# A change to a kernel

A Trainium2 kernel in raw Bass. Each change is traced through the code before it is run; then its result is given, and at the end why.

## The inputs

From the reference program:

~~~python
kernel_name = 'mk_adaln_ffn_d2_seqx_r8_b0f2a8'
~~~

The reference program's inputs, by name, type and shape:

~~~text
x: float32 [128, 32, 512]
itok_B_0_15: int32 [128]
itok_B_0_30: int32 [128]
L0_cond_weights: float32 [16, 32, 32]
L0_ffn_W_base: float32 [512, 512]
L0_ffn_b_base: float32 [512]
L0_ffn_enc0: float32 [32, 512]
L0_ffn_enc1: float32 [8, 512]
L0_ffn_coefs0: float32 [3, 512, 32]
L0_ffn_coefs1: float32 [3, 512, 8]
L0_ffn_mask0: bool [3, 512, 32]
L0_ffn_mask1: bool [3, 512, 8]
L1_cond_weights: float32 [32, 32, 32]
L1_ffn_kernel: bool [512, 512]
L1_ffn_scale: float32 []
~~~

## The kernel

This version passes the check below.

~~~python
from contextlib import ExitStack
import numpy as np
import concourse.bass as bass
from concourse import mybir
from concourse.bass import IndirectOffsetOnAxis
P = 128
SAMPLES, C, T = 128, 32, 512
PER_TILE = P // C
TILES = SAMPLES // PER_TILE
CHUNKS = T // P
KINDS0, KINDS1 = 16, 32
EXPERTS, R0, R1 = 3, 32, 8
R = R0 + R1
HALF = T // 2
QUARTER = T // 4 + 1
ENC_LOW = P // 2
SCALING = 16.0 / 32.0
LAYERS = 2
RING = 4
PAIR = 2
TURNS = TILES // RING
def fourier_basis():
    t = np.arange(QUARTER, dtype=np.float64)
    f = np.empty((T, QUARTER), np.float64)
    f[0] = 1.0 / np.sqrt(T)
    for k in range(1, (T - 1) // 2 + 1):
        angle = 2.0 * np.pi * ((k * t) % T) / T
        f[2 * k - 1] = np.sqrt(2.0 / T) * np.cos(angle)
        f[2 * k] = np.sqrt(2.0 / T) * np.sin(angle)
    f[T - 1] = np.where(t % 2 == 0, 1.0, -1.0) / np.sqrt(T)
    return np.ascontiguousarray(f.reshape(P, CHUNKS, QUARTER).astype(np.float32))
def build(nc, x, x_t, kinds_in, mix0, w_base, b_base, enc, coefs, masks,
          mix1, sign_bits, scale, basis, out):
    f32, f32r, u8 = mybir.dt.float32, mybir.dt.float32r, mybir.dt.uint8
    i32, u32 = mybir.dt.int32, mybir.dt.uint32
    ALU, ACT = mybir.AluOpType, mybir.ActivationFunctionType
    bf16 = mybir.dt.bfloat16
    x_tiles = x.rearrange("(n s) c t -> n (s c) t", s=PER_TILE)
    xt_tiles = x_t
    out_tiles = out.rearrange("(n s) c t -> n (s c) t", s=PER_TILE)
    mix_rows = [mix.rearrange("k c d -> (k c) d") for mix in (mix0, mix1)]
    ctx = ExitStack()
    with ctx:
        def sb(name, shape, dt):
            return ctx.enter_context(nc.sbuf_tensor(name, shape, dt))
        def bank(name):
            return ctx.enter_context(nc.psum_tensor(name, [P, T], f32))
        def sem(name):
            return ctx.enter_context(nc.semaphore(name))
        kinds = sb("kinds", [P, TILES, LAYERS], i32)
        channel = sb("channel", [P, 1], i32)
        partition = sb("partition", [P, 1], i32)
        row_of = sb("row_of", [P, TILES, LAYERS], i32)
        row_now = sb("row_now", [P, RING, LAYERS], i32)
        gathered = sb("gathered", [P, RING, LAYERS, C], f32)
        mix0_parts = sb("mix0_parts", [P, RING, 2, C], f32r)
        blocks0 = sb("blocks0", [P, RING, 2, P], f32r)
        blocks1 = sb("blocks1", [P, RING, P], f32)
        idle = sb("idle", [P, T], bf16)
        w_sb = sb("w_sb", [P, CHUNKS, T], f32)
        basis_sb = sb("basis_sb", [P, CHUNKS, QUARTER], f32)
        coefs_sb = sb("coefs_sb", [P, EXPERTS, CHUNKS, R], f32)
        masks_sb = sb("masks_sb", [P, EXPERTS, CHUNKS, R], u8)
        masked = sb("masked", [P, EXPERTS, CHUNKS, R], f32)
        pair = sb("pair", [P, CHUNKS, R], f32)
        decode = sb("decode", [P, CHUNKS + 2, 2, ENC_LOW], f32)
        enc_sb = sb("enc_sb", [P, T], f32)
        enc_parts = sb("enc_parts", [P, T], f32r)
        constant2 = sb("constant2", [P, 1], f32)
        sines = sb("sines", [P, 2, QUARTER], f32)
        spectrum = sb("spectrum", [P, T], f32)
        spectrum_high = sb("spectrum_high", [P, T], f32r)
        spectrum_low = sb("spectrum_low", [P, T], f32r)
        bits_sb = sb("bits_sb", [P, CHUNKS, T], u8)
        a_high = sb("a_high", [P, CHUNKS, T], f32r)
        a_low = sb("a_low", [P, CHUNKS, T], f32r)
        b_sign = sb("b_sign", [P, CHUNKS, T], f32r)
        ident = sb("ident", [P, P], f32)
        bias = sb("bias", [P, T], f32)
        scale_sb = sb("scale_sb", [P, 1], f32)
        warm = sb("warm", [P, 1], f32)
        x_in = sb("x_in", [P, RING, T], f32)
        xt_in = sb("xt_in", [P, RING, T], f32)
        x1 = sb("x1", [P, RING, T], f32)
        xt_high = sb("xt_high", [P, PAIR, T], f32r)
        xt_low = sb("xt_low", [P, PAIR, T], f32r)
        z_high = sb("z_high", [P, PAIR, T], f32r)
        z_low = sb("z_low", [P, PAIR, T], f32r)
        y_high = sb("y_high", [P, PAIR, T], f32r)
        y_low = sb("y_low", [P, PAIR, T], f32r)
        z_ps = [bank(f"z_ps{k}") for k in range(PAIR)]
        f0_ps, f1_ps = bank("f0_ps"), bank("f1_ps")
        a_ps = [bank(f"a_ps{k}") for k in range(CHUNKS)]
        y_ps = a_ps[2:4]
        halves = [slice(half * T // 2, (half + 1) * T // 2) for half in range(2)]
        end_ps = [a_ps[half][:, 0:T // 2] for half in range(2)]
        sine_ps = [sums[:, 0:QUARTER] for sums in (z_ps)]
        cosine_ps = [sums[:, 0:QUARTER] for sums in (f1_ps, f0_ps)]
        kinds_loaded, partition_ready, channel_ready, row_of_ready = (
            sem("kinds_loaded"), sem("partition_ready"), sem("channel_ready"), sem("row_of_ready"))
        blocks_zero, idle_zero = sem("blocks_zero"), sem("idle_zero")
        w_loaded = [sem(f"w_loaded{half}") for half in range(2)]
        basis_loaded = sem("basis_loaded")
        coefs_loaded, masks_loaded = sem("coefs_loaded"), sem("masks_loaded")
        enc_loaded, bits_loaded, bias_loaded, scale_loaded = (
            sem("enc_loaded"), sem("bits_loaded"), sem("bias_loaded"), sem("scale_loaded"))
        ident_zero, ident_ready = sem("ident_zero"), sem("ident_ready")
        masked_ready, pair_ready, decode_ready = sem("masked_ready"), sem("pair_ready"), sem("decode_ready")
        enc_zero, decode_zero = sem("enc_zero"), sem("decode_zero")
        negated, sines_done, cosines_done, sines_ready = (
            sem("negated"), sem("sines_done"), sem("cosines_done"), sem("sines_ready"))
        constant_ready, quarters_ready = sem("constant_ready"), sem("quarters_ready")
        enc_high_ready, enc_low_ready = sem("enc_high_ready"), sem("enc_low_ready")
        spectrum_high_ready, spectrum_low_ready = sem("spectrum_high_ready"), sem("spectrum_low_ready")
        a_done, a_high_ready, a_low_ready, b_ready = sem("a_done"), sem("a_high_ready"), sem("a_low_ready"), sem("b_ready")
        x_loaded = [sem(f"x_loaded{s}") for s in range(RING)]
        xt_loaded = [sem(f"xt_loaded{s}") for s in range(RING)]
        stored = [sem(f"stored{s}") for s in range(RING)]
        rows_gathered = [sem(f"rows_gathered{s}") for s in range(RING)]
        rows_named, mix_high_ready, mix_low_ready, expanded = (
            sem("rows_named"), sem("mix_high_ready"), sem("mix_low_ready"), sem("expanded"))
        ended, biased = sem("ended"), sem("biased")
        xt_high_ready, xt_low_ready, fed0 = sem("xt_high_ready"), sem("xt_low_ready"), sem("fed0")
        z_high_ready, z_low_ready, mixed0, x1_ready = (
            sem("z_high_ready"), sem("z_low_ready"), sem("mixed0"), sem("x1_ready"))
        mixed1, y_high_ready, y_low_ready, fed1, out_ready = (
            sem("mixed1"), sem("y_high_ready"), sem("y_low_ready"), sem("fed1"), sem("out_ready"))
        block = ctx.enter_context(nc.Block())
        def load_w(queue, half):
            part = slice(2 * half, 2 * half + 2)
            queue.dma_start(w_sb[:, part, :], w_base.rearrange("(c p) d -> p c d", p=P)[:, part, :]).then_inc(w_loaded[half], 16)
        @block.sync
        def _(sp):
            sp.dma_start(coefs_sb[:, :, :, :], coefs).then_inc(coefs_loaded, 16)
            sp.dma_start(basis_sb[:, :, :], basis).then_inc(basis_loaded, 16)
            load_w(sp, 0)
            sp.dma_start(xt_in[:, 1, :], xt_tiles[1]).then_inc(xt_loaded[1], 16)
            sp.dma_start(bias[:, :], b_base.partition_broadcast(P)).then_inc(bias_loaded, 16)
            sp.dma_start(x_in[:, 0, :], x_tiles[0]).then_inc(x_loaded[0], 16)
            sp.dma_start(xt_in[:, 2, :], xt_tiles[2]).then_inc(xt_loaded[2], 16)
            sp.dma_start(bits_sb[:, :, :], sign_bits.rearrange("(c p) f -> p c f", p=P)).then_inc(bits_loaded, 16)
            sp.dma_start(scale_sb[:, :], scale.partition_broadcast(P)).then_inc(scale_loaded, 16)
            for slot in range(1, RING):
                sp.dma_start(x_in[:, slot, :], x_tiles[slot]).then_inc(x_loaded[slot], 16)
            sp.dma_start(xt_in[:, 3, :], xt_tiles[3]).then_inc(xt_loaded[3], 16)
            def load(tile, slot):
                sp.wait_ge(xt_low_ready, tile - RING + 1)
                sp.dma_start(xt_in[:, slot, :], xt_tiles[bass.ds(tile, 1)].rearrange("a p t -> (a p) t")
                             ).then_inc(xt_loaded[slot], 16)
                sp.wait_ge(biased, tile - RING + 1)
                sp.dma_start(x_in[:, slot, :], x_tiles[bass.ds(tile, 1)].rearrange("a p t -> (a p) t")
                             ).then_inc(x_loaded[slot], 16)
            def store(tile, slot):
                sp.wait_ge(out_ready, tile + 1)
                sp.dma_start(out_tiles[bass.ds(tile, 1)].rearrange("a p t -> (a p) t"), x1[:, slot, :]
                             ).then_inc(stored[slot], 16)
            with sp.Fori(0, TURNS - 1) as turn:
                for u in range(RING):
                    load(turn * RING + u + RING, u)
                    store(turn * RING + u, u)
            for tile in range(TILES - RING, TILES - 1):
                store(tile, tile % RING)
            for half, columns in enumerate(halves):
                sp.wait_ge(out_ready, TILES + half)
                sp.dma_start(out_tiles[TILES - 1][:, columns], x1[:, (TILES - 1) % RING, columns]).then_inc(ended, 16)
            for slot in range(RING):
                sp.wait_ge(stored[slot], 16 * len(range(slot, TILES - 1, RING)))
            sp.wait_ge(ended, 32)
        @block.gpsimd
        def _(pool):
            nc.gpsimd.memset(enc_sb[:, :], 0.0).then_inc(enc_zero, 1)
            nc.gpsimd.iota(partition[:, :], pattern=[[0, 1]], base=0, channel_multiplier=1).then_inc(partition_ready, 1)
            nc.gpsimd.memset(ident[:, :], 0.0).then_inc(ident_zero, 1)
            pool.wait_ge(ident_zero, 1)
            nc.gpsimd.affine_select(out=ident[:, :], in_=ident[:, :], compare_op=ALU.not_equal, fill=1.0, base=0,
                                    pattern=[[-1, P]], channel_multiplier=1).then_inc(ident_ready, 1)
            nc.gpsimd.memset(blocks0[:, :, :, :].bitcast(f32), 0.0).then_inc(blocks_zero, 1)
            def gather(rows, slot):
                for layer in range(LAYERS):
                    nc.gpsimd.indirect_dma_start(gathered[:, slot, layer, :], None, mix_rows[layer],
                                                 IndirectOffsetOnAxis(rows[:, layer:layer + 1].bitcast(u32), 0)
                                                 ).then_inc(rows_gathered[slot], 16)
            def add_bias(slot, turn):
                pool.wait_ge(x_loaded[slot], 16 * turn + 16)
                nc.gpsimd.tensor_tensor(out=x1[:, slot, :], in0=x_in[:, slot, :], in1=bias[:, :],
                                        op=ALU.add).then_inc(biased, 1)
            def name_rows(tile, slot):
                nc.gpsimd.tensor_copy(row_now[:, slot, :], row_of[:, bass.ds(tile, 1), :].rearrange("p a l -> p (a l)")
                                      ).then_inc(rows_named, 1)
            def prepare(tile, slot, turn, recycled=True, more=True, bias_too=True):
                if more:
                    pool.wait_ge(expanded, 2 * PER_TILE * (tile + 1))
                    name_rows(tile + RING, slot)
                    pool.wait_ge(rows_named, tile + 1)
                if recycled:
                    pool.wait_ge(stored[slot], 16 * turn)
                if bias_too:
                    add_bias(slot, turn)
                if more:
                    gather(row_now[:, slot, :], slot)
            pool.wait_ge(row_of_ready, 1)
            gather(row_of[:, 0, :], 0)
            gather(row_of[:, 1, :], 1)
            pool.wait_ge(bias_loaded, 16)
            add_bias(0, 0)
            gather(row_of[:, 2, :], 2)
            add_bias(1, 0)
            gather(row_of[:, 3, :], 3)
            for slot in range(RING):
                prepare(slot, slot, 0, recycled=False, bias_too=(slot >= 2))
            with pool.Fori(1, TURNS - 1) as turn:
                for slot in range(RING):
                    prepare(turn * RING + slot, slot, turn)
            for tile in range((TURNS - 1) * RING, TILES):
                prepare(tile, tile % RING, tile // RING, more=(tile + RING < TILES))
        @block.scalar
        def _(act):
            act.dma_start(masks_sb[:, :, :, :], masks).then_inc(masks_loaded, 16)
            act.dma_start(kinds[:, :, :], kinds_in).then_inc(kinds_loaded, 16)
            act.wait_ge(enc_zero, 1)
            for first in (0, ENC_LOW):
                act.dma_start(enc_sb[first:first + R, :], enc).then_inc(enc_loaded, 16)
            load_w(act, 1)
            act.dma_start(xt_in[:, 0, :], xt_tiles[0]).then_inc(xt_loaded[0], 16)
            act.wait_ge(idle_zero, 1)
            nc.scalar.activation(warm[:, :], idle[:, 0:1], ACT.Copy)
            def split_mix(slot, turn):
                act.wait_ge(rows_gathered[slot], 16 * LAYERS * (turn + 1))
                nc.scalar.activation(mix0_parts[:, slot, 0, :], gathered[:, slot, 0, :], ACT.Copy).then_inc(mix_high_ready, 1)
            def expand1(slot, tile, recycled=True):
                if recycled:
                    act.wait_ge(mixed1, tile - RING + 1)
                for j in range(PER_TILE):
                    part = slice(j * C, (j + 1) * C)
                    nc.scalar.activation(blocks1[part, slot, part], gathered[part, slot, 1, :], ACT.Copy).then_inc(expanded, 1)
            def expand0(slot, tile):
                act.wait_ge(mix_low_ready, tile + 1)
                for j in range(PER_TILE):
                    part = slice(j * C, (j + 1) * C)
                    nc.scalar.activation(blocks0[part, slot, :, part], mix0_parts[part, slot, :, :].bitcast(f32),
                                         ACT.Copy).then_inc(expanded, 1)
            def high_xt(tile, slot, turn, recycled=True):
                act.wait_ge(xt_loaded[slot], 16 * turn + 16)
                if recycled:
                    act.wait_ge(fed0, tile - 1)
                nc.scalar.activation(xt_high[:, slot % PAIR, :], xt_in[:, slot, :], ACT.Copy).then_inc(xt_high_ready, 1)
            def high_z(tile, slot, recycled=True):
                act.wait_ge(fed0, tile + 1)
                if recycled:
                    act.wait_ge(mixed0, tile - 1)
                nc.scalar.activation(z_high[:, slot % PAIR, :], z_ps[slot % PAIR][:, :], ACT.Copy).then_inc(z_high_ready, 1)
            def high_y(tile, slot, recycled=True):
                act.wait_ge(mixed1, tile + 1)
                if recycled:
                    act.wait_ge(fed1, tile - 1)
                nc.scalar.activation(y_high[:, slot % PAIR, :], y_ps[slot % PAIR][:, :], ACT.Copy).then_inc(y_high_ready, 1)
            def spectrum_side(half):
                act.wait_ge(quarters_ready, 2 * half + 2)
                nc.scalar.activation(spectrum_high[:, halves[half]], spectrum[:, halves[half]], ACT.Copy, scale=SCALING
                                     ).then_inc(spectrum_high_ready, 1)
            for n in range(2):
                act.wait_ge(sines_done, n + 1)
                nc.scalar.activation(sines[:, n, :], sine_ps[n], ACT.Copy).then_inc(sines_ready, 1)
            act.wait_ge(enc_loaded, 32)
            nc.scalar.activation(enc_parts[:, :], enc_sb[:, :], ACT.Copy).then_inc(enc_high_ready, 1)
            spectrum_side(0)
            spectrum_side(1)
            high_xt(0, 0, 0, recycled=False)
            for k in range(CHUNKS):
                act.wait_ge(a_done, k + 1)
                nc.scalar.activation(a_high[:, k, :], a_ps[k][:, :], ACT.Copy).then_inc(a_high_ready, 1)
            high_xt(1, 1, 0, recycled=False)
            split_mix(0, 0)
            act.wait_ge(blocks_zero, 2)
            expand1(0, 0, recycled=False)
            high_z(0, 0, recycled=False)
            expand0(0, 0)
            high_xt(2, 2, 0)
            split_mix(1, 0)
            high_z(1, 1, recycled=False)
            expand1(1, 1, recycled=False)
            expand0(1, 1)
            def step(tile, u, turn, early=False, new=True):
                high_y(tile, u, recycled=not early or u >= PAIR)
                split_mix((u + 2) % RING, turn + (u + 2) // RING)
                if new:
                    high_xt(tile + 3, (u + 3) % RING, turn + (u + 3) // RING)
                high_z(tile + 2, (u + 2) % RING)
                expand1((u + 2) % RING, tile + 2, recycled=not early or u >= 2)
                expand0((u + 2) % RING, tile + 2)
            for u in range(RING):
                step(u, u, 0, early=True)
            with act.Fori(1, TURNS - 1) as turn:
                for u in range(RING):
                    step(turn * RING + u, u, turn)
            step(TILES - 4, 0, TURNS - 1)
            step(TILES - 3, 1, TURNS - 1, new=False)
            high_y(TILES - 2, 2)
            high_y(TILES - 1, 3)
        @block.vector
        def _(dve):
            nc.vector.memset(idle[:, :], 0.0).then_inc(idle_zero, 1)
            nc.vector.memset(decode[:, :, :, :], 0.0).then_inc(decode_zero, 1)
            nc.vector.memset(blocks1[:, :, :], 0.0).then_inc(blocks_zero, 1)
            dve.wait_ge(partition_ready, 1)
            nc.vector.tensor_scalar(channel[:, :], partition[:, :], C - 1, None, ALU.bitwise_and).then_inc(channel_ready, 1)
            dve.wait_ge(coefs_loaded, 16)
            dve.wait_ge(masks_loaded, 16)
            nc.vector.tensor_tensor(out=masked[:, :, :, :], in0=coefs_sb[:, :, :, :], in1=masks_sb[:, :, :, :], op=ALU.mult).then_inc(masked_ready, 1)
            dve.wait_ge(masked_ready, 1)
            nc.vector.tensor_tensor(out=pair[:, :, :], in0=masked[:, 0, :, :], in1=masked[:, 1, :, :], op=ALU.add).then_inc(pair_ready, 1)
            dve.wait_ge(pair_ready, 1)
            dve.wait_ge(decode_zero, 1)
            for copy in range(2):
                nc.vector.tensor_tensor(out=decode[:, 0:CHUNKS, copy, 0:R], in0=pair[:, :, :], in1=masked[:, 2, :, :], op=ALU.add).then_inc(decode_ready, 1)
            dve.wait_ge(decode_ready, 2)
            nc.vector.tensor_scalar(decode[:, CHUNKS:, :, 0:R], decode[:, 1:3, :, 0:R], -1.0, None, ALU.mult).then_inc(negated, 1)
            dve.wait_ge(channel_ready, 1)
            dve.wait_ge(kinds_loaded, 16)
            nc.vector.tensor_scalar(row_of[:, :, :], kinds[:, :, :], float(C), channel[:, :], ALU.mult, ALU.add).then_inc(row_of_ready, 1)
            def low_xt(tile, slot, recycled=True):
                dve.wait_ge(xt_high_ready, tile + 1)
                if recycled:
                    dve.wait_ge(fed0, tile - 1)
                nc.vector.tensor_tensor(out=xt_low[:, slot % PAIR, :], in0=xt_in[:, slot, :],
                                        in1=xt_high[:, slot % PAIR, :].bitcast(f32), op=ALU.subtract).then_inc(xt_low_ready, 1)
            def low_mix(tile, slot):
                dve.wait_ge(mix_high_ready, tile + 1)
                nc.vector.tensor_tensor(out=mix0_parts[:, slot, 1, :], in0=gathered[:, slot, 0, :],
                                        in1=mix0_parts[:, slot, 0, :].bitcast(f32), op=ALU.subtract).then_inc(mix_low_ready, 1)
            dve.wait_ge(sines_ready, 1)
            nc.vector.tensor_scalar(constant2[:, :], sines[:, 0, 0:1], 2.0, None, ALU.mult).then_inc(constant_ready, 1)
            dve.wait_ge(constant_ready, 1)
            dve.wait_ge(cosines_done, 1)
            nc.vector.tensor_tensor(out=spectrum[:, 0:QUARTER], in0=cosine_ps[0], in1=sines[:, 0, :], op=ALU.add).then_inc(quarters_ready, 1)
            dve.wait_ge(cosines_done, 2)
            dve.wait_ge(sines_ready, 2)
            nc.vector.scalar_tensor_tensor(out=spectrum[:, HALF:QUARTER - 1:-1], in0=cosine_ps[1][:, 0:QUARTER - 1], scalar=constant2[:, :],
                                           in1=sines[:, 1, 0:QUARTER - 1], op0=ALU.add, op1=ALU.subtract).then_inc(quarters_ready, 1)
            nc.vector.tensor_tensor(out=spectrum[:, HALF + 1:HALF + QUARTER], in0=cosine_ps[1][:, 1:QUARTER], in1=sines[:, 1, 1:QUARTER],
                                    op=ALU.add).then_inc(quarters_ready, 1)
            nc.vector.scalar_tensor_tensor(out=spectrum[:, T - 1:HALF + QUARTER - 1:-1], in0=cosine_ps[0][:, 1:QUARTER - 1], scalar=constant2[:, :],
                                           in1=sines[:, 0, 1:QUARTER - 1], op0=ALU.add, op1=ALU.subtract).then_inc(quarters_ready, 1)
            dve.wait_ge(enc_high_ready, 1)
            nc.vector.tensor_tensor(out=enc_parts[ENC_LOW:, :], in0=enc_sb[ENC_LOW:, :], in1=enc_parts[ENC_LOW:, :].bitcast(f32),
                                    op=ALU.subtract).then_inc(enc_low_ready, 1)
            for half, columns in enumerate(halves):
                dve.wait_ge(spectrum_high_ready, half + 1)
                nc.vector.scalar_tensor_tensor(out=spectrum_low[:, columns], in0=spectrum[:, columns], scalar=SCALING,
                                               in1=spectrum_high[:, columns].bitcast(f32), op0=ALU.mult, op1=ALU.subtract
                                               ).then_inc(spectrum_low_ready, 1)
            def low_z(tile, slot, recycled=True):
                dve.wait_ge(z_high_ready, tile + 1)
                if recycled:
                    dve.wait_ge(mixed0, tile - 1)
                nc.vector.tensor_tensor(out=z_low[:, slot % PAIR, :], in0=z_ps[slot % PAIR][:, :],
                                        in1=z_high[:, slot % PAIR, :].bitcast(f32), op=ALU.subtract).then_inc(z_low_ready, 1)
            def low_y(tile, slot, recycled=True):
                dve.wait_ge(y_high_ready, tile + 1)
                if recycled:
                    dve.wait_ge(fed1, tile - 1)
                nc.vector.tensor_tensor(out=y_low[:, slot % PAIR, :], in0=y_ps[slot % PAIR][:, :],
                                        in1=y_high[:, slot % PAIR, :].bitcast(f32), op=ALU.subtract).then_inc(y_low_ready, 1)
            def residual0(tile, slot):
                dve.wait_ge(biased, tile + 1)
                dve.wait_ge(mixed0, tile + 1)
                nc.vector.tensor_tensor(out=x1[:, slot, :], in0=f0_ps[:, :], in1=x1[:, slot, :],
                                        op=ALU.add).then_inc(x1_ready, 1)
            def residual1(tile, slot):
                dve.wait_ge(fed1, tile + 1)
                nc.vector.scalar_tensor_tensor(out=x1[:, slot, :], in0=f1_ps[:, :], scalar=scale_sb[:, 0:1],
                                               in1=x1[:, slot, :], op0=ALU.mult, op1=ALU.add).then_inc(out_ready, 1)
            for k in range(CHUNKS):
                if k == 2:
                    low_xt(0, 0, recycled=False)
                dve.wait_ge(a_high_ready, k + 1)
                nc.vector.tensor_tensor(out=a_low[:, k, :], in0=a_ps[k][:, :], in1=a_high[:, k, :].bitcast(f32),
                                        op=ALU.subtract).then_inc(a_low_ready, 1)
            low_xt(1, 1, recycled=False)
            low_mix(0, 0)
            dve.wait_ge(bits_loaded, 16)
            nc.vector.tensor_scalar(b_sign[:, :, :], bits_sb[:, :, :], 2.0, -1.0, ALU.mult, ALU.add).then_inc(b_ready, 1)
            low_z(0, 0, recycled=False)
            low_xt(2, 2)
            low_mix(1, 1)
            low_z(1, 1, recycled=False)
            residual0(0, 0)
            dve.wait_ge(scale_loaded, 16)
            def step(tile, u, early=False, new=True):
                low_y(tile, u, recycled=not early or u >= PAIR)
                low_mix(tile + 2, (u + 2) % RING)
                if new:
                    low_xt(tile + 3, (u + 3) % RING)
                low_z(tile + 2, (u + 2) % RING)
                residual1(tile, u)
                residual0(tile + 1, (u + 1) % RING)
            for u in range(RING):
                step(u, u, early=True)
            with dve.Fori(1, TURNS - 1) as turn:
                for u in range(RING):
                    step(turn * RING + u, u)
            step(TILES - 4, 0)
            step(TILES - 3, 1, new=False)
            residual0(TILES - 1, 3)
            low_y(TILES - 2, 2)
            low_y(TILES - 1, 3)
            residual1(TILES - 2, 2)
            for half, columns in enumerate(halves):
                dve.wait_ge(fed1, TILES + half)
                nc.vector.scalar_tensor_tensor(out=x1[:, (TILES - 1) % RING, columns], in0=end_ps[half], scalar=scale_sb[:, 0:1],
                                               in1=x1[:, (TILES - 1) % RING, columns], op0=ALU.mult, op1=ALU.add).then_inc(out_ready, 1)
        @block.tensor
        def _(pe):
            pe.wait_ge(idle_zero, 1)
            def warm_up(count):
                for _ in range(count):
                    nc.tensor.matmul(f0_ps[:, :], idle[:, 0:P], idle[:, :], start=True, stop=True)
            def turn_w(half):
                pe.wait_ge(w_loaded[half], 16)
                for k in range(CHUNKS):
                    for c in (2 * half, 2 * half + 1):
                        nc.tensor.matmul(a_ps[k][:, c * P:(c + 1) * P], w_sb[:, c, k * P:(k + 1) * P], ident[:, :],
                                         start=(c == 0), stop=False, is_transpose=True, skip_group_check=True)
            warm_up(13)
            pe.wait_ge(decode_ready, 2)
            pe.wait_ge(basis_loaded, 16)
            def of_basis(to, first, second):
                nc.tensor.matmul(to, decode[:, first, :, :], basis_sb[:, first, :], start=True, stop=False)
                return nc.tensor.matmul(to, decode[:, second, :, :], basis_sb[:, (1, 2)[second - CHUNKS] if second >= CHUNKS else second, :],
                                        start=False, stop=True)
            of_basis(sine_ps[0], 0, 2).then_inc(sines_done, 1)
            pe.wait_ge(negated, 1)
            of_basis(sine_ps[1], 0, 5).then_inc(sines_done, 1)
            of_basis(cosine_ps[0], 3, 1).then_inc(cosines_done, 1)
            of_basis(cosine_ps[1], 3, 4).then_inc(cosines_done, 1)
            pe.wait_ge(ident_ready, 1)
            turn_w(0)
            turn_w(1)
            pe.wait_ge(enc_low_ready, 1)
            for k in range(CHUNKS):
                rows = slice(k * P, (k + 1) * P)
                for n, columns in enumerate(halves if k == 0 else [slice(0, T)]):
                    if k == 0:
                        pe.wait_ge(spectrum_high_ready, n + 1)
                    nc.tensor.matmul(a_ps[k][:, columns], enc_parts[:, rows], spectrum_high[:, columns],
                                     start=False, stop=False, skip_group_check=True)
                for n, columns in enumerate(halves if k == 0 else [slice(0, T)]):
                    if k == 0:
                        pe.wait_ge(spectrum_low_ready, n + 1)
                    last = nc.tensor.matmul(a_ps[k][:, columns], enc_parts[0:ENC_LOW, rows], spectrum_low[0:ENC_LOW, columns],
                                            start=False, stop=True, skip_group_check=True)
                last.then_inc(a_done, 1)
            def feed0_begin(tile, slot, early=False, first=False):
                pe.wait_ge(xt_high_ready, tile + 1)
                if not early:
                    pe.wait_ge(z_low_ready, tile - 1)
                for k in (0, 1):
                    if first:
                        pe.wait_ge(a_low_ready, k + 1)
                    for a in (a_high, a_low):
                        nc.tensor.matmul(z_ps[slot % PAIR][:, :], xt_high[:, slot % PAIR, k * P:(k + 1) * P], a[:, k, :],
                                         start=(k == 0 and a is a_high), stop=False)
                pe.wait_ge(xt_low_ready, tile + 1)
                for k in (0, 1):
                    nc.tensor.matmul(z_ps[slot % PAIR][:, :], xt_low[:, slot % PAIR, k * P:(k + 1) * P], a_high[:, k, :],
                                     start=False, stop=False)
            def feed0_end(slot, first=False):
                for k in (2, 3):
                    if first:
                        pe.wait_ge(a_low_ready, k + 1)
                    nc.tensor.matmul(z_ps[slot % PAIR][:, :], xt_low[:, slot % PAIR, k * P:(k + 1) * P], a_high[:, k, :],
                                     start=False, stop=False)
                    for a in (a_high, a_low):
                        last = nc.tensor.matmul(z_ps[slot % PAIR][:, :], xt_high[:, slot % PAIR, k * P:(k + 1) * P], a[:, k, :],
                                                start=False, stop=(k == 3 and a is a_low))
                last.then_inc(fed0, 1)
            def mix0(tile, slot, first=False):
                pe.wait_ge(expanded, 2 * PER_TILE * (tile + 1))
                pe.wait_ge(z_high_ready, tile + 1)
                if not first:
                    pe.wait_ge(x1_ready, tile)
                for part in range(2):
                    nc.tensor.matmul(f0_ps[:, :], blocks0[:, slot, part, :], z_high[:, slot % PAIR, :],
                                     start=(part == 0), stop=False)
                pe.wait_ge(z_low_ready, tile + 1)
                nc.tensor.matmul(f0_ps[:, :], blocks0[:, slot, 0, :], z_low[:, slot % PAIR, :],
                                 start=False, stop=True).then_inc(mixed0, 1)
            def mix1(tile, slot, early=False):
                pe.wait_ge(x1_ready, tile + 1)
                if not early:
                    pe.wait_ge(y_low_ready, tile - 1)
                for k in range(CHUNKS):
                    last = nc.tensor.matmul(y_ps[slot % PAIR][:, k * P:(k + 1) * P], x1[:, slot, k * P:(k + 1) * P],
                                            blocks1[:, slot, :], start=True, stop=True)
                last.then_inc(mixed1, 1)
            def feed1(tile, slot, to=f1_ps[:, :], columns=slice(0, T)):
                pe.wait_ge(y_high_ready, tile + 1)
                for k in range(CHUNKS):
                    nc.tensor.matmul(to, y_high[:, slot % PAIR, k * P:(k + 1) * P], b_sign[:, k, columns],
                                     start=(k == 0), stop=False)
                pe.wait_ge(y_low_ready, tile + 1)
                for k in range(CHUNKS):
                    last = nc.tensor.matmul(to, y_low[:, slot % PAIR, k * P:(k + 1) * P], b_sign[:, k, columns],
                                            start=False, stop=(k == CHUNKS - 1))
                last.then_inc(fed1, 1)
            feed0_begin(0, 0, early=True, first=True)
            feed0_end(0, first=True)
            feed0_begin(1, 1, early=True)
            feed0_end(1)
            mix0(0, 0, first=True)
            def step(tile, u, early=False):
                feed0_begin(tile + 2, (u + 2) % RING)
                mix1(tile, u, early=early)
                feed0_end((u + 2) % RING)
                if early and u == 0:
                    pe.wait_ge(b_ready, 1)
                else:
                    pe.wait_ge(out_ready, tile)
                feed1(tile, u)
                mix0(tile + 1, (u + 1) % RING)
            for u in range(RING):
                step(u, u, early=(u < PAIR))
            with pe.Fori(1, TURNS - 1) as turn:
                for u in range(RING):
                    step(turn * RING + u, u)
            step(TILES - 4, 0)
            step(TILES - 3, 1)
            mix0(TILES - 1, 3)
            mix1(TILES - 2, 2)
            mix1(TILES - 1, 3)
            pe.wait_ge(out_ready, TILES - 2)
            feed1(TILES - 2, 2)
            for half in range(2):
                feed1(TILES - 1, 3, end_ps[half], halves[half])
INPUTS = ["x", "x_t", "kinds", "L0_cond_weights", "L0_ffn_W_base", "L0_ffn_b_base", "enc", "coefs", "masks",
          "L1_cond_weights", "L1_ffn_kernel", "L1_ffn_scale"]
def by_partition(per_rank0, per_rank1):
    both = np.concatenate([np.asarray(per_rank0), np.asarray(per_rank1)], axis=2)
    return both.reshape(EXPERTS, P, CHUNKS, R).transpose(1, 0, 2, 3)
def kinds_by_partition(kind0, kind1):
    both = np.stack([np.asarray(k).reshape(TILES, PER_TILE) for k in (kind0, kind1)], axis=2)
    return np.repeat(both.transpose(1, 0, 2), C, axis=0)
def kernel(**inputs):
    import concourse.bacc as bacc
    from concourse.bass_utils import run_bass_kernel_spmd
    nc = bacc.Bacc("TRN2", target_bir_lowering=False, num_devices=1)
    inputs["x_t"] = np.asarray(inputs["x"]).reshape(TILES, P, CHUNKS, P).transpose(0, 3, 2, 1).reshape(TILES, P, T)
    inputs["kinds"] = kinds_by_partition(inputs["itok_B_0_15"], inputs["itok_B_0_30"])
    inputs["enc"] = np.concatenate([inputs["L0_ffn_enc0"], inputs["L0_ffn_enc1"]])
    inputs["coefs"] = by_partition(inputs["L0_ffn_coefs0"], inputs["L0_ffn_coefs1"])
    inputs["masks"] = by_partition(inputs["L0_ffn_mask0"], inputs["L0_ffn_mask1"])
    arrays = {name: np.ascontiguousarray(inputs[name]) for name in INPUTS}
    arrays["fourier_basis"] = fourier_basis()
    args = [nc.dram_tensor(f"in_{name}", a.shape, mybir.dt.from_np(a.dtype), kind="ExternalInput").ap()
            for name, a in arrays.items()]
    out = nc.dram_tensor("out_x", (SAMPLES, C, T), mybir.dt.float32, kind="ExternalOutput").ap()
    build(nc, *args, out)
    result = run_bass_kernel_spmd(nc, [{f"in_{name}": a for name, a in arrays.items()}], core_ids=[0])
    return result.results[0]["out_x"]
~~~

## The check

Each version is built for the chip and then run in the instruction-level simulator with its race detector on. The run must end, and the outputs must be finite and agree with the reference within bounds. A version can fail by a data race, a semaphore race, a deadlock, NaN or inf, wrong values, a read of memory that it has not written, or a refusal by the build. The simulator fills memory that was never written with NaN and refuses most reads of bytes that still belong to an earlier tile. The race detector takes semaphore waits and drains, with what follows from them, as order. Queue order serves between TensorE's matmuls and transposes, except in the row-tile case below; on another engine it does not order a compute instruction's write after an earlier compute instruction's read, whatever the distance. It also counts as data races, when nothing orders them, two engines on one PSUM bank and 32-partition quadrant, reads included; two matmuls from different row tiles of one tiling mode into one bank and quadrant; and two Pool instructions in which different Q7 cores both read or both write the same 16 partitions, the cores being counted from each operand's start partition. A wait on an engine's compute instruction covers its earlier compute instructions. Most reads of SBUF or PSUM bytes last written under another tensor's name are refused, padding included.

## Change 1, to the kernel above

~~~diff
--- before.py
+++ after.py
@@ -64,7 +64,7 @@
         masked = sb("masked", [P, EXPERTS, CHUNKS, R], f32)
         pair = sb("pair", [P, CHUNKS, R], f32)
         decode = sb("decode", [P, CHUNKS + 2, 2, ENC_LOW], f32)
-        enc_sb = sb("enc_sb", [P, T], f32)
+        enc_sb = sb("enc_sb", [ENC_LOW, T], f32)
         enc_parts = sb("enc_parts", [P, T], f32r)
         constant2 = sb("constant2", [P, 1], f32)
         sines = sb("sines", [P, 2, QUARTER], f32)
@@ -99,7 +99,7 @@
         kinds_loaded, partition_ready, channel_ready, row_of_ready = (
             sem("kinds_loaded"), sem("partition_ready"), sem("channel_ready"), sem("row_of_ready"))
         blocks_zero, idle_zero = sem("blocks_zero"), sem("idle_zero")
-        w_loaded = [sem(f"w_loaded{half}") for half in range(2)]
+        w_loaded = [sem(f"w_loaded{c}") for c in range(CHUNKS)]
         basis_loaded = sem("basis_loaded")
         coefs_loaded, masks_loaded = sem("coefs_loaded"), sem("masks_loaded")
         enc_loaded, bits_loaded, bias_loaded, scale_loaded = (
@@ -126,14 +126,14 @@
         mixed1, y_high_ready, y_low_ready, fed1, out_ready = (
             sem("mixed1"), sem("y_high_ready"), sem("y_low_ready"), sem("fed1"), sem("out_ready"))
         block = ctx.enter_context(nc.Block())
-        def load_w(queue, half):
-            part = slice(2 * half, 2 * half + 2)
-            queue.dma_start(w_sb[:, part, :], w_base.rearrange("(c p) d -> p c d", p=P)[:, part, :]).then_inc(w_loaded[half], 16)
+        def load_w(queue, c):
+            queue.dma_start(w_sb[:, c, :], w_base[c * P:(c + 1) * P, :]).then_inc(w_loaded[c], 16)
         @block.sync
         def _(sp):
             sp.dma_start(coefs_sb[:, :, :, :], coefs).then_inc(coefs_loaded, 16)
             sp.dma_start(basis_sb[:, :, :], basis).then_inc(basis_loaded, 16)
-            load_w(sp, 0)
+            for c in range(CHUNKS - 1):
+                load_w(sp, c)
             sp.dma_start(xt_in[:, 1, :], xt_tiles[1]).then_inc(xt_loaded[1], 16)
             sp.dma_start(bias[:, :], b_base.partition_broadcast(P)).then_inc(bias_loaded, 16)
             sp.dma_start(x_in[:, 0, :], x_tiles[0]).then_inc(x_loaded[0], 16)
@@ -168,7 +168,7 @@
             sp.wait_ge(ended, 32)
         @block.gpsimd
         def _(pool):
-            nc.gpsimd.memset(enc_sb[:, :], 0.0).then_inc(enc_zero, 1)
+            nc.gpsimd.memset(enc_sb[0:ENC_LOW, :], 0.0).then_inc(enc_zero, 1)
             nc.gpsimd.iota(partition[:, :], pattern=[[0, 1]], base=0, channel_multiplier=1).then_inc(partition_ready, 1)
             nc.gpsimd.memset(ident[:, :], 0.0).then_inc(ident_zero, 1)
             pool.wait_ge(ident_zero, 1)
@@ -194,6 +194,8 @@
                     pool.wait_ge(rows_named, tile + 1)
                 if recycled:
                     pool.wait_ge(stored[slot], 16 * turn)
+                if not more:
+                    pool.wait_ge(xt_low_ready, min(tile + 2, TILES))
                 if bias_too:
                     add_bias(slot, turn)
                 if more:
@@ -202,10 +204,12 @@
             gather(row_of[:, 0, :], 0)
             gather(row_of[:, 1, :], 1)
             pool.wait_ge(bias_loaded, 16)
+            pool.wait_ge(xt_low_ready, 1)
             add_bias(0, 0)
             gather(row_of[:, 2, :], 2)
+            gather(row_of[:, 3, :], 3)
+            pool.wait_ge(xt_low_ready, 3)
             add_bias(1, 0)
-            gather(row_of[:, 3, :], 3)
             for slot in range(RING):
                 prepare(slot, slot, 0, recycled=False, bias_too=(slot >= 2))
             with pool.Fori(1, TURNS - 1) as turn:
@@ -218,9 +222,8 @@
             act.dma_start(masks_sb[:, :, :, :], masks).then_inc(masks_loaded, 16)
             act.dma_start(kinds[:, :, :], kinds_in).then_inc(kinds_loaded, 16)
             act.wait_ge(enc_zero, 1)
-            for first in (0, ENC_LOW):
-                act.dma_start(enc_sb[first:first + R, :], enc).then_inc(enc_loaded, 16)
-            load_w(act, 1)
+            act.dma_start(enc_sb[0:R, :], enc).then_inc(enc_loaded, 16)
+            load_w(act, CHUNKS - 1)
             act.dma_start(xt_in[:, 0, :], xt_tiles[0]).then_inc(xt_loaded[0], 16)
             act.wait_ge(idle_zero, 1)
             nc.scalar.activation(warm[:, :], idle[:, 0:1], ACT.Copy)
@@ -258,11 +261,11 @@
                 act.wait_ge(quarters_ready, 2 * half + 2)
                 nc.scalar.activation(spectrum_high[:, halves[half]], spectrum[:, halves[half]], ACT.Copy, scale=SCALING
                                      ).then_inc(spectrum_high_ready, 1)
+            act.wait_ge(enc_loaded, 16)
+            nc.scalar.activation(enc_parts[0:ENC_LOW, :], enc_sb[:, :], ACT.Copy).then_inc(enc_high_ready, 1)
             for n in range(2):
                 act.wait_ge(sines_done, n + 1)
                 nc.scalar.activation(sines[:, n, :], sine_ps[n], ACT.Copy).then_inc(sines_ready, 1)
-            act.wait_ge(enc_loaded, 32)
-            nc.scalar.activation(enc_parts[:, :], enc_sb[:, :], ACT.Copy).then_inc(enc_high_ready, 1)
             spectrum_side(0)
             spectrum_side(1)
             high_xt(0, 0, 0, recycled=False)
@@ -328,6 +331,9 @@
                 dve.wait_ge(mix_high_ready, tile + 1)
                 nc.vector.tensor_tensor(out=mix0_parts[:, slot, 1, :], in0=gathered[:, slot, 0, :],
                                         in1=mix0_parts[:, slot, 0, :].bitcast(f32), op=ALU.subtract).then_inc(mix_low_ready, 1)
+            dve.wait_ge(enc_high_ready, 1)
+            nc.vector.tensor_tensor(out=enc_parts[ENC_LOW:, :], in0=enc_sb[:, :], in1=enc_parts[0:ENC_LOW, :].bitcast(f32),
+                                    op=ALU.subtract).then_inc(enc_low_ready, 1)
             dve.wait_ge(sines_ready, 1)
             nc.vector.tensor_scalar(constant2[:, :], sines[:, 0, 0:1], 2.0, None, ALU.mult).then_inc(constant_ready, 1)
             dve.wait_ge(constant_ready, 1)
@@ -341,9 +347,6 @@
                                     op=ALU.add).then_inc(quarters_ready, 1)
             nc.vector.scalar_tensor_tensor(out=spectrum[:, T - 1:HALF + QUARTER - 1:-1], in0=cosine_ps[0][:, 1:QUARTER - 1], scalar=constant2[:, :],
                                            in1=sines[:, 0, 1:QUARTER - 1], op0=ALU.add, op1=ALU.subtract).then_inc(quarters_ready, 1)
-            dve.wait_ge(enc_high_ready, 1)
-            nc.vector.tensor_tensor(out=enc_parts[ENC_LOW:, :], in0=enc_sb[ENC_LOW:, :], in1=enc_parts[ENC_LOW:, :].bitcast(f32),
-                                    op=ALU.subtract).then_inc(enc_low_ready, 1)
             for half, columns in enumerate(halves):
                 dve.wait_ge(spectrum_high_ready, half + 1)
                 nc.vector.scalar_tensor_tensor(out=spectrum_low[:, columns], in0=spectrum[:, columns], scalar=SCALING,
@@ -370,9 +373,8 @@
                 dve.wait_ge(fed1, tile + 1)
                 nc.vector.scalar_tensor_tensor(out=x1[:, slot, :], in0=f1_ps[:, :], scalar=scale_sb[:, 0:1],
                                                in1=x1[:, slot, :], op0=ALU.mult, op1=ALU.add).then_inc(out_ready, 1)
+            low_xt(0, 0, recycled=False)
             for k in range(CHUNKS):
-                if k == 2:
-                    low_xt(0, 0, recycled=False)
                 dve.wait_ge(a_high_ready, k + 1)
                 nc.vector.tensor_tensor(out=a_low[:, k, :], in0=a_ps[k][:, :], in1=a_high[:, k, :].bitcast(f32),
                                         op=ALU.subtract).then_inc(a_low_ready, 1)
@@ -386,11 +388,10 @@
             low_z(1, 1, recycled=False)
             residual0(0, 0)
             dve.wait_ge(scale_loaded, 16)
-            def step(tile, u, early=False, new=True):
+            def step(tile, u, early=False):
                 low_y(tile, u, recycled=not early or u >= PAIR)
                 low_mix(tile + 2, (u + 2) % RING)
-                if new:
-                    low_xt(tile + 3, (u + 3) % RING)
+                low_xt(tile + 3, (u + 3) % RING)
                 low_z(tile + 2, (u + 2) % RING)
                 residual1(tile, u)
                 residual0(tile + 1, (u + 1) % RING)
@@ -400,7 +401,11 @@
                 for u in range(RING):
                     step(turn * RING + u, u)
             step(TILES - 4, 0)
-            step(TILES - 3, 1, new=False)
+            low_y(TILES - 3, 1)
+            low_mix(TILES - 1, 3)
+            residual0(TILES - 2, 2)
+            low_z(TILES - 1, 3)
+            residual1(TILES - 3, 1)
             residual0(TILES - 1, 3)
             low_y(TILES - 2, 2)
             low_y(TILES - 1, 3)
@@ -412,15 +417,14 @@
         @block.tensor
         def _(pe):
             pe.wait_ge(idle_zero, 1)
-            def warm_up(count):
+            def warm_up(count, to=f0_ps):
                 for _ in range(count):
-                    nc.tensor.matmul(f0_ps[:, :], idle[:, 0:P], idle[:, :], start=True, stop=True)
-            def turn_w(half):
-                pe.wait_ge(w_loaded[half], 16)
+                    nc.tensor.matmul(to[:, :], idle[:, 0:P], idle[:, :], start=True, stop=True)
+            def turn_w(c, first=False):
+                pe.wait_ge(w_loaded[c], 16)
                 for k in range(CHUNKS):
-                    for c in (2 * half, 2 * half + 1):
-                        nc.tensor.matmul(a_ps[k][:, c * P:(c + 1) * P], w_sb[:, c, k * P:(k + 1) * P], ident[:, :],
-                                         start=(c == 0), stop=False, is_transpose=True, skip_group_check=True)
+                    nc.tensor.matmul(a_ps[k][:, c * P:(c + 1) * P], w_sb[:, c, k * P:(k + 1) * P], ident[:, :],
+                                     start=first, stop=False, is_transpose=True, skip_group_check=True)
             warm_up(13)
             pe.wait_ge(decode_ready, 2)
             pe.wait_ge(basis_loaded, 16)
@@ -434,22 +438,33 @@
             of_basis(cosine_ps[0], 3, 1).then_inc(cosines_done, 1)
             of_basis(cosine_ps[1], 3, 4).then_inc(cosines_done, 1)
             pe.wait_ge(ident_ready, 1)
-            turn_w(0)
+            turn_w(0, first=True)
             turn_w(1)
+            pe.wait_ge(sines_ready, 1)
+            warm_up(2, z_ps[0])
+            turn_w(CHUNKS - 1)
+            warm_up(2, z_ps[0])
+            turn_w(2)
+            def high_sum(k):
+                nc.tensor.matmul(a_ps[k][:, :], enc_parts[:, k * P:(k + 1) * P], spectrum_high[:, :],
+                                 start=False, stop=False, skip_group_check=True)
+            def low_sum(k):
+                nc.tensor.matmul(a_ps[k][:, :], enc_parts[0:ENC_LOW, k * P:(k + 1) * P], spectrum_low[0:ENC_LOW, :],
+                                 start=False, stop=True, skip_group_check=True).then_inc(a_done, 1)
             pe.wait_ge(enc_low_ready, 1)
-            for k in range(CHUNKS):
-                rows = slice(k * P, (k + 1) * P)
-                for n, columns in enumerate(halves if k == 0 else [slice(0, T)]):
-                    if k == 0:
-                        pe.wait_ge(spectrum_high_ready, n + 1)
-                    nc.tensor.matmul(a_ps[k][:, columns], enc_parts[:, rows], spectrum_high[:, columns],
-                                     start=False, stop=False, skip_group_check=True)
-                for n, columns in enumerate(halves if k == 0 else [slice(0, T)]):
-                    if k == 0:
-                        pe.wait_ge(spectrum_low_ready, n + 1)
-                    last = nc.tensor.matmul(a_ps[k][:, columns], enc_parts[0:ENC_LOW, rows], spectrum_low[0:ENC_LOW, columns],
-                                            start=False, stop=True, skip_group_check=True)
-                last.then_inc(a_done, 1)
+            pe.wait_ge(spectrum_high_ready, 2)
+            for k in range(CHUNKS - 1):
+                high_sum(k)
+            pe.wait_ge(spectrum_low_ready, 2)
+            for k in range(CHUNKS - 1):
+                low_sum(k)
+            high_sum(CHUNKS - 1)
+            low_sum(CHUNKS - 1)
+            def feed0_part(slot, xt, a, k, start=False, stop=False):
+                for half, columns in enumerate(halves):
+                    last = nc.tensor.matmul(z_ps[slot % PAIR][:, columns], xt[:, slot % PAIR, k * P:(k + 1) * P], a[:, k, columns],
+                                            start=(start and half == 0), stop=stop, skip_group_check=True)
+                return last
             def feed0_begin(tile, slot, early=False, first=False):
                 pe.wait_ge(xt_high_ready, tile + 1)
                 if not early:
@@ -458,21 +473,17 @@
                     if first:
                         pe.wait_ge(a_low_ready, k + 1)
                     for a in (a_high, a_low):
-                        nc.tensor.matmul(z_ps[slot % PAIR][:, :], xt_high[:, slot % PAIR, k * P:(k + 1) * P], a[:, k, :],
-                                         start=(k == 0 and a is a_high), stop=False)
+                        feed0_part(slot, xt_high, a, k, start=(k == 0 and a is a_high))
                 pe.wait_ge(xt_low_ready, tile + 1)
                 for k in (0, 1):
-                    nc.tensor.matmul(z_ps[slot % PAIR][:, :], xt_low[:, slot % PAIR, k * P:(k + 1) * P], a_high[:, k, :],
-                                     start=False, stop=False)
+                    feed0_part(slot, xt_low, a_high, k)
             def feed0_end(slot, first=False):
                 for k in (2, 3):
                     if first:
                         pe.wait_ge(a_low_ready, k + 1)
-                    nc.tensor.matmul(z_ps[slot % PAIR][:, :], xt_low[:, slot % PAIR, k * P:(k + 1) * P], a_high[:, k, :],
-                                     start=False, stop=False)
+                    feed0_part(slot, xt_low, a_high, k)
                     for a in (a_high, a_low):
-                        last = nc.tensor.matmul(z_ps[slot % PAIR][:, :], xt_high[:, slot % PAIR, k * P:(k + 1) * P], a[:, k, :],
-                                                start=False, stop=(k == 3 and a is a_low))
+                        last = feed0_part(slot, xt_high, a, k, stop=(k == 3 and a is a_low))
                 last.then_inc(fed0, 1)
             def mix0(tile, slot, first=False):
                 pe.wait_ge(expanded, 2 * PER_TILE * (tile + 1))
@@ -508,23 +519,26 @@
             feed0_begin(1, 1, early=True)
             feed0_end(1)
             mix0(0, 0, first=True)
-            def step(tile, u, early=False):
+            def step(tile, u, early=False, last=False):
                 feed0_begin(tile + 2, (u + 2) % RING)
                 mix1(tile, u, early=early)
+                if last:
+                    mix0(tile + 1, (u + 1) % RING)
                 feed0_end((u + 2) % RING)
                 if early and u == 0:
                     pe.wait_ge(b_ready, 1)
                 else:
                     pe.wait_ge(out_ready, tile)
                 feed1(tile, u)
-                mix0(tile + 1, (u + 1) % RING)
+                if not last:
+                    mix0(tile + 1, (u + 1) % RING)
             for u in range(RING):
                 step(u, u, early=(u < PAIR))
             with pe.Fori(1, TURNS - 1) as turn:
                 for u in range(RING):
                     step(turn * RING + u, u)
             step(TILES - 4, 0)
-            step(TILES - 3, 1)
+            step(TILES - 3, 1, last=True)
             mix0(TILES - 1, 3)
             mix1(TILES - 2, 2)
             mix1(TILES - 1, 3)
~~~

### Trace

1. The diff, in order.
 - `enc_sb` becomes `[ENC_LOW, T]`, that is 64 partitions. `w_loaded` becomes four semaphores, and `load_w` moves one chunk `c` each: SP loads 0, 1, 2 and ACT loads 3.
 - The Pool memset covers `enc_sb[0:ENC_LOW]`.
 - Pool gains `xt_low_ready` waits: 1 before `add_bias(0, 0)`, 3 before `add_bias(1, 0)`, and `min(tile + 2, TILES)` when `not more`. `gather` of slot 3 moves before `add_bias(1, 0)`.
 - ACT loads `enc` once, waits for 16, and writes `enc_parts[0:ENC_LOW]` before the sines.
 - DVE writes `enc_parts[ENC_LOW:]` from partitions 0..63 and does so earlier. `low_xt(0)` goes before the `a_low` loop. The step for tile 29 is written out, with `residual0(30)` before `low_z(31)`.
 - PE has a per-chunk `turn_w` in order 0, 1, 3, 2, warm-ups into `z_ps[0]`, regrouped encoder sums, `feed0` split into column halves, and `mix0(30)` ahead of `feed0_end` in the last step.

2. Encoder data. The memset writes partitions 0..63. ACT waits `enc_zero` 1 and then DMAs `enc_sb[0:R, :]`, with R = 40. Rows 40..63 keep zeros. `act.wait_ge(enc_loaded, 16)` matches the single DMA. ACT writes `enc_parts[0:64]`. DVE waits `enc_high_ready` 1, so it is behind memset, DMA and ACT.
 All 128 partitions of `enc_parts` are then written, high above and low below, before PE's `pe.wait_ge(enc_low_ready, 1)`. The `[64, T]` shapes of out, in0 and in1 agree.

3. Is the DVE subtract legal with inputs at partition 0 and output at 64? Both SBUF inputs start in quadrant 0, so it is not the two-quadrant case that the Trainium skill's VectorE page names as able to hang. That page's model tracks the output's start quadrant separately from the inputs', so such a move is an ordinary instruction that may be held. Sixty-four partitions from 64 stay inside 128. Values: row 64+r holds enc[r] minus high[r]. Since `decode` carries two copies of the 40 columns at 0 and 64, spectrum row 64+r equals row r. The product is the same as before.

4. W chunks. `w_base[c * P:(c + 1) * P, :]` is [128, 512] into `w_sb[:, c, :]`, the same bytes as the rearranged form. Each semaphore gets one increment of 16 and `turn_w(c)` waits 16.
 Only chunk 0 has `start=first` true, and it runs first in every `a_ps[k]`. Does order 3 before 2 matter? By the skill's PSUM page `first_mm` clears the bits of the whole bank, so columns of 1, 3 and 2 overwrite and set their bits (an fp32 transpose sets them). The later `start=False` sums add on all 512 columns.

5. Warm-ups into `z_ps[0]`. That bank held `sine_ps[0]`, read only by ACT's first sine copy. `pe.wait_ge(sines_ready, 1)` is met only by that copy, since ACT increments in order. ACT's second copy reads `z_ps[1]`, another bank. DVE reads only `sines` in SBUF and the cosines in `f1_ps` and `f0_ps`. Later `feed0_begin(0)` starts the bank anew on the same PE queue. No overlap is left.

6. Encoder sums. PE waits `spectrum_high_ready` 2, issues high for k = 0, 1, 2, waits `spectrum_low_ready` 2, issues low 0, 1, 2, then high 3 and low 3. `a_done` rises in order k = 0..3, and ACT waits k + 1 before reading bank k. At count 1 ACT reads `a_ps[0]`, which PE no longer touches; the same holds for 1 and 2. High 3 writes bank 3 only, which ACT reads at count 4. DVE reads bank k after `a_high_ready` k + 1. Row starts are 0 in both kinds, and a bank's high precedes its low.

7. Startup cycle? ACT runs enc, sines, spectrum sides, `high_xt(0)`, the four `a_high`. DVE runs enc_low, quarters, spectrum_low, then `low_xt(0)` on `xt_high_ready` 1, which comes before `a_high`. PE does not wait on `low_xt(0)` before the sums end. That closes.

8. Pool waits at the start. `xt_low_ready` 1 needs only the chain of step 7, not a Pool bias. Gathers for slots 0 and 1 are already issued. Gathers 2 and 3 follow, then the wait for 3, met by `low_xt(2)`. That needs `low_z(0)`, `high_z(0)`, `fed0` 1, and ACT's `split_mix(0, 0)`, `expand1`, `expand0(0, 0)` (which needs `mix_low_ready` 1 from DVE's earlier `low_mix(0, 0)`). None of those needs `biased`. DVE's `residual0(0, 0)` needs `biased` 1, already given. `residual0(1)` is in step 0 and needs `biased` 2, after `low_xt(2)`. SP's preloads of x 1..3 and xt 1..3 do not wait. No cycle.

9. Pool, middle trip. In the Fori `more` is true, so nothing was added; tile 16 runs as before.

10. Pool, last turn: 28 waits `xt_low_ready` 30, 29 waits 31, 30 and 31 wait 32. Count 30 comes from `low_xt(29)` in DVE step 26, and `residual0(28)` comes at the end of step 27. Count 31 is from step 27, before `residual0(29)` in step 28. Count 32 is from step 28's `low_xt(31)`, before `residual0(30)`.
 SP's `load(29)`, `load(30)`, `load(31)` wait `biased` 26, 27, 28 after `xt_low_ready` of the same counts. Can `load(31)` depend on tile 28's bias? No: `biased` 28 means tiles 0..27, all in the Fori. The last store ahead of it, `store(26)`, waits `out_ready` 27, from DVE step 26. Closed.

11. The `feed0` halves. For k = 0 with `a_high`, half 0 has start true and clears the whole bank's bits. Half 1 has start false and finds clear bits, so it overwrites. Later parts add. `stop` is passed for both halves, and the returned `last` is half 1 of the last part, which increments `fed0`; the skill's TensorE page has matmuls complete in program order. Counts per tile stay one.

12. PE tail. `step(29, last=True)`: `feed0_begin(31)` waits `z_low_ready` 30 and `xt_low_ready` 32. `mix1(29)` waits `x1_ready` 30. `mix0(30)` waits `expanded` 248, `z_high_ready` 31, `x1_ready` 30, `z_low_ready` 31. All come from step 28 of ACT and DVE. It writes `f0_ps` after `residual0(29)` has read it, and the open group is in `z_ps[1]`, another bank.
 `feed0_end(31)` then gives `fed0` 32, and `feed1(29)` needs `out_ready` 29 from DVE step 28.

13. DVE tail. `low_y(29)` and `low_mix(31)` need ACT's step 29 `high_y` and `split_mix`, which follow `mix1(29)`. `residual0(30)` waits `biased` 31 and `mixed0` 31, given by the moved `mix0(30)`. It writes x1 slot 2, and `x1_ready` becomes 31. `low_z(31)` waits `z_high_ready` 32, from `fed0` 32 and `mixed0` 30. `residual1(29)` waits `fed1` 30 and makes `out_ready` 30.
 `mix0(31)` waits `x1_ready` 31, `expanded` 256 and `z_low_ready` 32, and `residual0(31)` follows. `mix1(30)` waits `x1_ready` 31 and `y_low_ready` 29; `mix1(31)` waits 32 and 30. Both waits are met before DVE's `low_y(30)`. The later `feed1` lines are unchanged.

14. Weighing. No semaphore gained a second unordered producer, and every buffer is written before its readers. The riskiest new access is the warm-up into `z_ps[0]` beside ACT's sine copy, closed by `pe.wait_ge(sines_ready, 1)`. Next is the cross-quadrant subtract into `enc_parts[ENC_LOW:]`, closed by the common start of its inputs and by `enc_high_ready`. The forecast is a pass.

Verdict before the run: it passes the check (chance of passing: 90 in 100).

### Result

The version passed the check. It also gave the right result on a Trainium2 chip.

## Why change 1 passed

A near version failed with a data race:

~~~text
PsumBankConflict: PSUM bank conflict (core 0): PE WRITE(z_ps0) and the earlier Activation READ(z_ps0) both use PSUM bank 0, partitions 0-31, and nothing orders them: the earlier instruction is Activation instruction #8 and engine PE is only synchronized with Activation instructions through #0.
Prior Instruction I-379 : ACT Activation wait:S[sines_done]>=1 out=[dt.float32@sines_set:[[258, 128], [1, 129]]] in=[dt.float32@z_ps0_set:[[512, 128], [1, 129]], 0, 1, 0] func=ActivationFunctionType.Copy  update:S[sines_ready]++1
[cut]
~~~

From that version to this one:

~~~diff
--- before.py
+++ after.py
@@ -441,4 +441,5 @@
             turn_w(0, first=True)
             turn_w(1)
+            pe.wait_ge(sines_ready, 1)
             warm_up(2, z_ps[0])
             turn_w(CHUNKS - 1)
~~~

The riskiest addition is `warm_up(2, z_ps[0])`. `z_ps[0]` is also `sine_ps[0]`, which ACT copies out with `nc.scalar.activation(sines[:, n, :], sine_ps[n], ACT.Copy)`. PE would otherwise reach the warm-up having waited, since its matmuls into `sine_ps[0]`, only on `negated`, `ident_ready`, `w_loaded[0]` and `w_loaded[1]`. None of these follows that copy. The added `pe.wait_ge(sines_ready, 1)` is first met by it, so the read ends before PE writes.

The near version lacked only this line. Its message names a PE write to `z_ps0` against ACT's earlier read: I-379, which waits `sines_done>=1` and updates `sines_ready`, with PE synchronized with ACT only through #0. The write is likely the first warm-up matmul.

The check's rule, that two engines on one PSUM bank and quadrant need an order, decides it, and the PSUM skill page calls such an overlap a hardware error. Before the change, PE next wrote `z_ps[0]` in `feed0_begin(0, ...)`, behind `pe.wait_ge(xt_high_ready, tile + 1)`, which ACT raises after its sine copies.

The other moves hold too: `enc_low_ready` covers both halves of `enc_parts`, and the tail waits form no cycle.

The trace in hindsight. The forecast was right. Step 5 decided it: it names the sine copy and closes the warm-up with `pe.wait_ge(sines_ready, 1)`, the line the near version lacked.

Step 6 is false where it says of `a_ps[0]` "which PE no longer touches; the same holds for 1 and 2". PE writes `a_ps[0]` and `a_ps[1]` again as `end_ps` in the last `feed1` calls, and `a_ps[2]` as `y_ps[0]` in `mix1`. These come after the setup reads: `mix1(0)` waits `x1_ready` 1, which DVE raises after its `a_low` loop.

Step 10 is false where it says of tiles 0..27 "all in the Fori": Pool biases tiles 0..3 before its Fori, which covers tiles 4..27. Its conclusion stands, since tile 28 is not among them.

The result settles the doubts about the cross-quadrant subtract, the chunk order 0, 1, 3, 2, the halved `feed0` matmuls and the Pool waits, since the version passed the check and gave the right result on a chip.

To carry over. When dummy matmuls are put into a PSUM bank that served as scratch, find the last ACT or DVE read of that bank and check that a PE wait before the first dummy write can be met only after that read.
